# Layer-0 first projection as a three-term float32r product from tile 2 on, with the split halves stored in reused SBUF buffers and the TensorE, ScalarE and VectorE order of a slot rearranged

A Trainium2 kernel in raw Bass, reviewed for correctness before it was run.

## The reference

~~~python
import numpy as np
import jax
import jax.numpy as jnp
def _softmax(x, axis=-1):
    return jax.nn.softmax(x, axis=axis)
def _gelu(x):
    return jax.nn.gelu(x, approximate=True)
def _silu(x):
    return jax.nn.silu(x)
def _sigmoid(x):
    return jax.nn.sigmoid(x)
def _layernorm(x, axis=-1, eps=1e-05):
    m = jnp.mean(x, axis=axis, keepdims=True)
    v = jnp.var(x, axis=axis, keepdims=True)
    return (x - m) / jnp.sqrt(v + eps)
def _scatter_add(tgt, idx, src, axis=0):
    return tgt.at[idx].add(src)
def _segment_sum(src, seg, n):
    return jax.ops.segment_sum(src, seg, n)
kernel_name = 'mk_cond_resid_d2_seqx_r2_4dc504'
def setup_inputs(seed: int=0):
    np.random.seed(seed)
    _w = jnp.asarray
    def _rec_inputs():
        import jax
        import jax.numpy as jnp
        _rk = jax.random.key(seed)
        x = -7.109e-05 + 0.9999 * jax.random.normal(jax.random.fold_in(_rk, 1), (8, 1024, 512), jnp.float32)
        _lenS = 1024 - jax.random.randint(jax.random.fold_in(_rk, 7), (8,), 0, max(1, 1024 // 4) + 1, jnp.int32)
        _lenS2 = 1024 - jax.random.randint(jax.random.fold_in(_rk, 8), (8,), 0, max(1, 1024 // 4) + 1, jnp.int32)
        itok_B_0_8 = jax.random.randint(jax.random.fold_in(_rk, 11), (8,), 0, 9, jnp.int32)
        condB_tauraws = -5.74692 + 0.777674 * jax.random.normal(jax.random.fold_in(_rk, 12), (8,), jnp.float32)
        cond_256 = -0.000235209 + 0.019331 * jax.random.normal(jax.random.fold_in(_rk, 13), (8, 128), jnp.float32)
        condB_bn2 = jnp.zeros((8,), jnp.float32)
        cond_1024 = -4.10585e-05 + 0.0199478 * jax.random.normal(jax.random.fold_in(_rk, 15), (8, 512), jnp.float32)
        return (x, itok_B_0_8, condB_tauraws, cond_256, condB_bn2, cond_1024)
    x, itok_B_0_8, condB_tauraws, cond_256, condB_bn2, cond_1024 = _rec_inputs()
    def _L0_cond_setup():
        import jax, jax.numpy as jnp
        import numpy as np
        LN_EPS = 1e-05
        key = jax.random.key(seed)
        ks = jax.random.split(key, 8)
        B, S, H, A, L = (32, 1024, 512, 128, 10)
        return {'hidden_states': jax.random.normal(ks[0], (B, S, H), dtype=jnp.float32), 'language_ids': jax.random.randint(ks[1], (B,), 0, L, dtype=jnp.int64), 'W1': jax.random.normal(ks[2], (L, H, A), dtype=jnp.float32) * (1.0 / np.sqrt(H)), 'b1': jnp.zeros((L, A), dtype=jnp.float32), 'W2': jax.random.normal(ks[3], (L, A, H), dtype=jnp.float32) * (1.0 / np.sqrt(A)), 'b2': jnp.zeros((L, H), dtype=jnp.float32), 'gamma': jnp.ones((L, H), dtype=jnp.float32), 'beta': jnp.zeros((L, H), dtype=jnp.float32)}
    _L0_cond_all = _L0_cond_setup()
    _L0_cond_in = {k: v for k, v in _L0_cond_all.items() if k in ('W1', 'b1', 'W2', 'b2', 'gamma', 'beta')}
    del _L0_cond_all
    def _L1_cond_setup():
        import jax, jax.numpy as jnp
        import numpy as np
        import math
        B, T, E, D = (4, 1024, 512, 4)
        def _tau_init(t):
            a = 0.1 ** (1.0 / max(t - 1, 1))
            tt = -math.log(max(a, 1e-10))
            return math.log(math.exp(tt) - 1 + 1e-10)
        def causal_ema(b, tau_raw):
            alpha = jnp.exp(-jax.nn.softplus(tau_raw)).astype(b.dtype)
            def step(h, bt):
                h = alpha * h + bt
                return (h, h)
            h0 = jnp.zeros((b.shape[0], b.shape[2]), b.dtype)
            _, hs = jax.lax.scan(step, h0, jnp.swapaxes(b, 0, 1))
            return jnp.swapaxes(hs, 0, 1)
        key = jax.random.key(seed)
        ks = jax.random.split(key, 10)
        s = 0.02
        return {'x': jax.random.normal(ks[0], (B, T, E), jnp.float32), 'tau_ctx': jnp.float32(_tau_init(max(T // 2, 4))), 'tau_raws': jnp.array([_tau_init(max(T // 2 ** i, 2)) for i in range(D)], jnp.float32), 'Wg': jax.random.normal(ks[1], (E, 2 * E), jnp.float32) * s, 'bg': jnp.full((E,), -0.5, jnp.float32), 'Wn1': jax.random.normal(ks[2], (E // 4, E), jnp.float32) * s, 'bn1': jnp.zeros((E // 4,), jnp.float32), 'Wn2': jax.random.normal(ks[3], (D, E // 4), jnp.float32) * s, 'bn2': jnp.zeros((D,), jnp.float32), 'blend': jax.random.normal(ks[4], (D, E), jnp.float32) * s, 'Wsoma': jax.random.normal(ks[5], (E, E), jnp.float32) * s, 'bsoma': jnp.zeros((E,), jnp.float32), 'Wtemp': jax.random.normal(ks[6], (E, E), jnp.float32) * s, 'btemp': jnp.zeros((E,), jnp.float32), 'Wout': jax.random.normal(ks[7], (E, E), jnp.float32) * s, 'gamma': jnp.ones((E,), jnp.float32), 'beta': jnp.zeros((E,), jnp.float32)}
    _L1_cond_all = _L1_cond_setup()
    _L1_cond_in = {k: v for k, v in _L1_cond_all.items() if k in ('tau_ctx', 'Wg', 'bg', 'Wn1', 'bn1', 'Wsoma', 'bsoma', 'Wtemp', 'btemp', 'Wout', 'gamma', 'beta')}
    del _L1_cond_all
    return {'x': x, 'itok_B_0_8': itok_B_0_8, 'condB_tauraws': condB_tauraws, 'cond_256': cond_256, 'condB_bn2': condB_bn2, 'cond_1024': cond_1024, 'L0_cond_W1': _L0_cond_in['W1'], 'L0_cond_b1': _L0_cond_in['b1'], 'L0_cond_W2': _L0_cond_in['W2'], 'L0_cond_b2': _L0_cond_in['b2'], 'L0_cond_gamma': _L0_cond_in['gamma'], 'L0_cond_beta': _L0_cond_in['beta'], 'L1_cond_tau_ctx': _L1_cond_in['tau_ctx'], 'L1_cond_Wg': _L1_cond_in['Wg'], 'L1_cond_bg': _L1_cond_in['bg'], 'L1_cond_Wn1': _L1_cond_in['Wn1'], 'L1_cond_bn1': _L1_cond_in['bn1'], 'L1_cond_Wsoma': _L1_cond_in['Wsoma'], 'L1_cond_bsoma': _L1_cond_in['bsoma'], 'L1_cond_Wtemp': _L1_cond_in['Wtemp'], 'L1_cond_btemp': _L1_cond_in['btemp'], 'L1_cond_Wout': _L1_cond_in['Wout'], 'L1_cond_gamma': _L1_cond_in['gamma'], 'L1_cond_beta': _L1_cond_in['beta']}
def reference(x, itok_B_0_8, condB_tauraws, cond_256, condB_bn2, cond_1024, L0_cond_W1, L0_cond_b1, L0_cond_W2, L0_cond_b2, L0_cond_gamma, L0_cond_beta, L1_cond_tau_ctx, L1_cond_Wg, L1_cond_bg, L1_cond_Wn1, L1_cond_bn1, L1_cond_Wsoma, L1_cond_bsoma, L1_cond_Wtemp, L1_cond_btemp, L1_cond_Wout, L1_cond_gamma, L1_cond_beta):
    import jax
    import jax.numpy as jnp
    def _L0_cond_ref(hidden_states, language_ids, W1, b1, W2, b2, gamma, beta):
        import jax, jax.numpy as jnp
        import numpy as np
        LN_EPS = 1e-05
        w1 = W1[language_ids]
        w2 = W2[language_ids]
        h = jnp.einsum('bsh,bha->bsa', hidden_states, w1) + b1[language_ids][:, None, :]
        h = jax.nn.relu(h)
        adapted = jnp.einsum('bsa,bah->bsh', h, w2) + b2[language_ids][:, None, :]
        x = hidden_states + adapted
        mean = jnp.mean(x, axis=-1, keepdims=True)
        var = jnp.mean(jnp.square(x - mean), axis=-1, keepdims=True)
        normed = (x - mean) * jax.lax.rsqrt(var + LN_EPS)
        return normed * gamma[language_ids][:, None, :] + beta[language_ids][:, None, :]
    def _L1_cond_ref(x, tau_ctx, tau_raws, Wg, bg, Wn1, bn1, Wn2, bn2, blend, Wsoma, bsoma, Wtemp, btemp, Wout, gamma, beta):
        import jax, jax.numpy as jnp
        import numpy as np
        import math
        B, T, E, D = (4, 1024, 512, 4)
        def _tau_init(t):
            a = 0.1 ** (1.0 / max(t - 1, 1))
            tt = -math.log(max(a, 1e-10))
            return math.log(math.exp(tt) - 1 + 1e-10)
        def causal_ema(b, tau_raw):
            alpha = jnp.exp(-jax.nn.softplus(tau_raw)).astype(b.dtype)
            def step(h, bt):
                h = alpha * h + bt
                return (h, h)
            h0 = jnp.zeros((b.shape[0], b.shape[2]), b.dtype)
            _, hs = jax.lax.scan(step, h0, jnp.swapaxes(b, 0, 1))
            return jnp.swapaxes(hs, 0, 1)
        ctx = causal_ema(x, tau_ctx)
        gate_in = jnp.concatenate([x, ctx], axis=-1)
        wg = jax.nn.sigmoid(jnp.einsum('btc,ec->bte', gate_in, Wg) + bg)
        gated = x * wg
        h1 = jax.nn.gelu(jnp.einsum('btc,hc->bth', x, Wn1) + bn1, approximate=False)
        mod = 0.5 + jax.nn.sigmoid(jnp.einsum('bth,dh->btd', h1, Wn2) + bn2)
        traces = jax.vmap(lambda tau, m: causal_ema(gated * m[..., None], tau))(tau_raws, jnp.moveaxis(mod, -1, 0))
        blend_w = jax.nn.softmax(blend, axis=0)
        temporal = jnp.einsum('dbtc,dc->btc', traces, blend_w)
        gate = jax.nn.sigmoid(jnp.einsum('btc,ec->bte', temporal, Wtemp) + btemp)
        soma = jax.nn.gelu(jnp.einsum('btc,ec->bte', x, Wsoma) + bsoma, approximate=False)
        out = jnp.einsum('btc,ec->bte', soma * gate, Wout)
        mu = out.mean(-1, keepdims=True)
        var = out.var(-1, keepdims=True)
        return (out - mu) / jnp.sqrt(var + 1e-05) * gamma + beta
    x = x + _L0_cond_ref(x, itok_B_0_8, L0_cond_W1, L0_cond_b1, L0_cond_W2, L0_cond_b2, L0_cond_gamma, L0_cond_beta)
    x = x + _L1_cond_ref(x, L1_cond_tau_ctx, condB_tauraws, L1_cond_Wg, L1_cond_bg, L1_cond_Wn1, L1_cond_bn1, cond_256, condB_bn2, cond_1024, L1_cond_Wsoma, L1_cond_bsoma, L1_cond_Wtemp, L1_cond_btemp, L1_cond_Wout, L1_cond_gamma, L1_cond_beta)
    return x
_drawn_inputs = setup_inputs
def setup_inputs(seed=0):
    import zlib
    import numpy as np
    out = dict(_drawn_inputs(seed))
    spreads = {'condB_bn2': (0.0, 2.0),
     'L0_cond_b1': (0.0, 0.1),
     'L0_cond_b2': (0.0, 0.1),
     'L0_cond_gamma': (1.0, 0.2),
     'L0_cond_beta': (0.0, 0.1),
     'L1_cond_bg': (-0.5, 0.6),
     'L1_cond_bn1': (0.0, 2.0),
     'L1_cond_bsoma': (0.0, 0.1),
     'L1_cond_btemp': (0.0, 0.8),
     'L1_cond_gamma': (1.0, 0.2),
     'L1_cond_beta': (0.0, 0.1)}
    factors = {'condB_tauraws': 8.0, 'cond_256': 8.0, 'cond_1024': 28.323, 'L1_cond_Wn1': 8.0}
    for name, (base, spread) in spreads.items():
        noise = np.random.default_rng([zlib.crc32(name.encode()), seed]).standard_normal(out[name].shape)
        drawn = base * np.exp(spread * noise) if base else spread * noise
        out[name] = jnp.asarray(drawn.astype(out[name].dtype))
    for name, factor in factors.items():
        out[name] = (out[name] * factor).astype(out[name].dtype)
    return out
~~~

## The kernel before

This version passed the check below.

Parts that the change does not touch are left out, as marked.

~~~python
import concourse.bass as bass
from concourse import mybir
from contextlib import ExitStack
P = 128
BATCHES, SEQ, C = 8, 1024, 512
A = 128
D = 8
LANGS = 10
TOK = 512
TILES = BATCHES * SEQ // TOK
NB = TOK // P
NC = C // P
L = 32
NI = P // L
NQ = 4
NH = D // NQ
SPANS = TOK // L
LEVELS = 10
EPS = 1e-5
HC = C // 2
PIECES = NB * NH * 2
AT_DBITS = 0
AT_DMASK = AT_DBITS + 5 * L
AT_QBITS = AT_DMASK + L
AT_QMASK = AT_QBITS + 5 * 32
AT_TBITS = AT_QMASK + 32
AT_RBITS = AT_TBITS + 5 * L
AT_IMASK = AT_RBITS + 5
AT_EBITS = AT_IMASK + NI
AT_EMASK = AT_EBITS + 5
BITS = AT_EMASK + D
AL_JD, AL_Q, AL_ROW, AL_CTX = 0, 1, 3, 11
ALS = 12
def cond_resid_kernel(nc, x, xc, ids, w1, w2, b1, b2, g0, be0, wg, wn1, wsoma, wtemp, wout, wn2,
                      bg, g1, be1, cols, taus, bn2, blend, eye, bits, out):
    F = mybir.dt.float32
    R = mybir.dt.float32r
    ALU = mybir.AluOpType
    ACT = mybir.ActivationFunctionType
    AX = mybir.AxisListType
    out_tiles = out.rearrange("b (h t) c -> (b h) t c", t=TOK)
    ctx = ExitStack()
    with ctx:
        def sb(name, shape, dt=F):
            return ctx.enter_context(nc.sbuf_tensor(name, shape, dt))
        def sb_two_ways(name, shape):
            with nc.sbuf_tensor(f"{name}_f", shape, F) as plain:
                pass
            return plain, sb(f"{name}_r", shape, R)
        def bank(name):
            return ctx.enter_context(nc.psum_tensor(name, [P, 512], F))
        def sem(name):
            return ctx.enter_context(nc.semaphore(name))
# ... lines 54 to 69 left out
        W2_raw, W2_lo = sb_two_ways("W2", [P, C])
        W2 = [sb("W2_hi", [P, C], R), W2_lo]
        b2_row = sb("b2_row", [P, C])
        gamma0_row = sb("gamma0_row", [P, C])
        beta0_row = sb("beta0_row", [P, C])
        ident = sb("ident", [P, P])
        w_qs = sb("w_qs", [P, NH, C])
        w_jd = sb("w_jd", [P, C])
        Epow_raw, Epow_lo = sb_two_ways("Epow", [P, NB, P])
        Epow = [sb("Epow_hi", [P, NB, P], R), Epow_lo]
        Eend_raw, Eend_lo = sb_two_ways("Eend", [P, P])
        Eend = [sb("Eend_hi", [P, P], R), Eend_lo]
        grep = [sb(f"grep_{n}", [P, NI, C]) for n in range(2)]
        x_t = grep[0]
        xT = grep[1]
        x1_back = grep[1]
        hid, hid_lo = sb_two_ways("T_sb0", [P, C])
        T_sb1, hid_hi = sb_two_ways("T_sb1", [P, C])
        T_sb = [hid, T_sb1]
        x1 = [sb(f"x1_{n}", [P, NB, C]) for n in range(2)]
        x1T = [sb(f"x1T_{p}", [P, NC, TOK], R) for p in ("hi", "lo")]
        seq = [sb(f"seq_{p}", [P, NC, TOK], R) for p in ("hi", "lo")]
        Arep = sb("Arep", [P, NB * NI, NH, L])
        Bm = sb("Bm", [P, NB, NI, D])
        g, soma_hi = sb_two_ways("g", [P, NB, C])
        U = sb("U", [P, 4, NI, HC])
        res = U[:, 0:2, :, :].rearrange("p n i c -> p (n i c)").rearrange("p (b c) -> p b c", c=C)
        ema = U[:, 2:4, :, :].rearrange("p n i c -> p (n i c)").rearrange("p (n t) -> p n t", t=TOK)
        m_nat = U[:, 3, NI - 1, 0:NB * D].rearrange("p (b d) -> p b d", d=D)
        m_rep = U[:, 3, NI - 1, 64:64 + NB * NI * NH].rearrange("p (x h) -> p x h", h=NH)
        spare0, V_hi = sb_two_ways("V_hi", [P, C])
        spare1, V_lo = sb_two_ways("V_lo", [P, C])
        V = [V_hi, V_lo]
        soma, soma_lo = sb_two_ways("soma", [P, NC, TOK])
        stats = sb("stats", [P, 16 * NB])
        columns = sb("columns", [P, 11])
        col, alpha_ctx, b1_col = columns[:, 0:9], columns[:, 9:10], columns[:, 10:11]
        Wn2 = sb("Wn2", [P, D])
# ... lines 108 to 114 left out
        g_dram = nc.dram_tensor("g_blocks", [NB, P, C], F, kind="Internal").ap()
        x1_dram = nc.dram_tensor("x1_tiles", [2, P, NB * C], F, kind="Internal").ap()
# ... lines 117 to 146 left out
        names = {"h": 1, "temp": 4, "n1": 1, "soma": 4, "trx": 4, "tt": 4, "out": 4, "y": 4, "wg": 4,
                 "m": 1, "mrep": 1, "S": 1, "Uused": PIECES // 2, "T": 4, "carry": 1}
        full = {n: sem(f"{n}_full") for n in names}
        blend_spread = sem("blend_spread")
        split_hi = sem("split_hi")
        somahi_ready, w2hi_ready, hidhi_ready = sem("somahi_ready"), sem("w2hi_ready"), sem("hidhi_ready")
        somalo_ready, w2lo_ready, hidlo_ready = sem("somalo_ready"), sem("w2lo_ready"), sem("hidlo_ready")
        h_ready, gate_ready, h1_ready, soma_ready = sem("h_ready"), sem("gate_ready"), sem("h1_ready"), sem("soma_ready")
        msig_ready, sig_ready, x1hi_ready = sem("msig_ready"), sem("sig_ready"), sem("x1hi_ready")
        T_ready, thi_ready, out_copied, emahi_ready = sem("T_ready"), sem("thi_ready"), sem("out_copied"), sem("emahi_ready")
        scaled_ready, carry_ready = sem("scaled_ready"), sem("carry_ready")
        setup_exp = sem("setup_exp")
        split_lo = [sem(f"split_lo{n}") for n in range(6)]
        setup_step = sem("setup_step")
        blend_ready = sem("blend_ready")
        tablehi_ready, tablelo_ready = sem("tablehi_ready"), sem("tablelo_ready")
        Vhi_ready, Vlo_ready, carrylo_ready = sem("Vhi_ready"), sem("Vlo_ready"), sem("carrylo_ready")
        tables_ready = sem("tables_ready")
        sg_ready, ln1_step = sem("sg_ready"), sem("ln1_step")
        y_ready, ln0_step, x1_ready = sem("y_ready"), sem("ln0_step"), sem("x1_ready")
        m_pre, m_ready, Bm_ready, mrep_ready, A_ready = sem("m_pre"), sem("m_ready"), sem("Bm_ready"), sem("mrep_ready"), sem("A_ready")
        pre_ready, g_ready, U_ready, V_ready = sem("pre_ready"), sem("g_ready"), sem("U_ready"), sem("V_ready")
        ema_ready, last_kept, emalo_ready = sem("ema_ready"), sem("last_kept"), sem("emalo_ready")
        x1lo_ready, tlo_ready = sem("x1lo_ready"), sem("tlo_ready")
        last_var, last_centred = sem("last_var"), sem("last_centred")
# ... lines 172 to 175 left out
        def state_rows(tile):
            return slice(0, P - D if tile & 1 else P)
        def earlier_rows(tile):
            return slice(0, P if tile & 1 else P - D)
        def upto(per_tile, tile, j):
            return tile * per_tile + (j + 1)
        def parts_of(k):
            return 0 < k <= TILES, 0 <= k < TILES, 0 <= k + 1 < TILES
        def groups_of(k):
            has_prev, has_cur, has_next = parts_of(k)
            order = []
            if has_prev:
                order += [("temp", k - 1, 0), ("temp", k - 1, 1)]
            if has_next and k != 0:
                order += [("h", k + 1, 0)]
            if has_prev:
                order += [("temp", k - 1, 2), ("temp", k - 1, 3)]
            if has_next:
                order += [("y", k + 1, b) for b in range(NB)]
            if k == -1:
                order += [("h", 1, 0)]
            if has_prev:
                order += [("out", k - 1, b) for b in range(NB)]
            if has_cur:
                order += [("soma", k, 0)] + [("wg", k, b) for b in range(NB)]
                order += [("soma", k, 1), ("soma", k, 2), ("tt", k, 0), ("soma", k, 3)]
                order += [("tt", k, b) for b in range(1, NB)]
            if has_next:
                order += [("trx", k + 1, 2), ("trx", k + 1, 3)]
# ... lines 205 to 226 left out
        def _(sp):
            def load_language(batch):
                one = sp.value_load(lang[0:1, batch:batch + 1], min_val=0, max_val=LANGS - 1)
                sp.dma_start(W1[:, :, :], w1[bass.ds(one, 1)].rearrange("a (n p) m -> p (a n) m", p=P)).then_inc(ld_w1, 16)
                sp.dma_start(b1_col, b1[bass.ds(one, 1)].rearrange("a (p m) -> p (a m)", p=P)).then_inc(ld_w1, 16)
                sp.dma_start(W2_raw[:, :], w2[bass.ds(one, 1)].rearrange("a p m -> p (a m)")).then_inc(ld_w2, 16)
                sp.dma_start(b2_row[:, :], b2[bass.ds(one, 1)].to_broadcast([P, C])).then_inc(ld_b2, 16)
# ... lines 234 to 241 left out
            def load_xT(tile):
                sp.dma_start(xT[:, :, :], xc[tile].rearrange("(n p) t -> p n t", p=P)).then_inc(ld_xT, 16)
            def keep_x1(tile):
                sp.wait_ge(x1_ready, upto(4, tile, NB - 1))
# ... lines 246 to 272 left out
            def slot(k):
                has_prev, has_cur, has_next = parts_of(k)
                def repeat_spans(b):
                    sp.wait_ge(g_stored[b], 16 * upto(1, k, 0))
                    if b == 2:
                        sp.wait_ge(U_ready, upto(PIECES, k, 3))
                    elif b == 3:
                        sp.wait_ge(g_ready, upto(4, k, b))
# ... lines 281 to 283 left out
                    for q in range(NQ):
                        sp.dma_start(spans_of(k, b)[q * L:(q + 1) * L, :, :],
                                     g_dram[b].rearrange("(i s) c -> s i c", i=NI)).then_inc(spans_in(k, b)[0], 16)
                if has_prev:
                    if has_next:
                        if k & 1:
                            load_language((k + 1) // 2)
                        sp.wait_ge(U_ready, upto(PIECES, k - 1, PIECES // 2 - 1))
                        load_xT(k + 1)
                        sp.wait_ge(U_ready, upto(PIECES, k - 1, 3 * PIECES // 4 - 1))
                        load_x(k + 1)
                        sp.wait_ge(full["h"], upto(1, k + 1, 0))
                    else:
                        sp.wait_ge(U_ready, upto(PIECES, k - 1, PIECES // 2 - 1))
                    sp.dma_start(x1_back[:, :, :].rearrange("p b c -> p (b c)"), x1_dram[(k - 1) & 1]).then_inc(ld_back, 16)
                    for b in range(NB):
# ... lines 300 to 315 left out
        def _(pool):
            def split_low(n):
                hi, lo, raw = halves[n]
                nc.gpsimd.tensor_tensor(lo, raw, hi.bitcast(F), ALU.subtract).then_inc(split_lo[n], 1)
            nc.gpsimd.memset(minus_half, -0.5).then_inc(half_ready, 1)
            pool.wait_ge(half_ready, 1)
            def slot(k):
                has_prev, has_cur, has_next = parts_of(k)
                new = x1[(k + 1) & 1]
                if k == 1:
                    pool.wait_ge(U_ready, upto(PIECES, 0, PIECES - 1))
                    pool.wait_ge(split_hi, 6)
                    split_low(5)
                if has_next:
                    pool.wait_ge(ld_x, 16 * upto(1, k + 1, 0))
                    if k & 1:
                        pool.wait_ge(ld_b2, 16 * ((k + 1) // 2 + 1))
                    if has_prev:
                        pool.wait_ge(U_ready, upto(PIECES, k - 1, PIECES - 1))
                        pool.wait_ge(x1_stored, 16 * upto(1, k - 1, 0))
                    for b in range(NB):
                        nc.gpsimd.tensor_tensor(new[:, b, :], x_t[:, b, :], b2_row[:, :], ALU.add).then_inc(xb2_ready, 1)
                    if k & 1:
                        pool.wait_ge(ld_norm, 32 * ((k + 1) // 2 + 1))
                    elif k == 0:
                        pool.wait_ge(y_ready, upto(4, 1, NB - 1))
                    for b in range(NB):
                        pool.wait_ge(xb2_ready, upto(4, k + 1, b))
                        nc.gpsimd.tensor_tensor(x_t[:, b, :], x_t[:, b, :], beta0_row[:, :], ALU.add).then_inc(xbeta_ready, 1)
                if has_prev:
                    pool.wait_ge(ld_back, 16 * upto(1, k - 1, 0))
                    if k == 1:
                        pool.wait_ge(ld_rows, 16 * 4)
                    for b in range(NB):
                        nc.gpsimd.tensor_tensor(x1_back[:, b, :], x1_back[:, b, :], beta1_row[:, :], ALU.add).then_inc(x1b_ready, 1)
                if has_next:
                    pool.wait_ge(ln0_step, upto(13, k + 1, 8))
                    nc.gpsimd.tensor_tensor(rstd0, rstd0, minus_half, ALU.pow).then_inc(rstd0_ready, 1)
                    if not has_cur:
                        pool.wait_ge(split_hi, 2)
                        pool.wait_ge(x1_ready, upto(4, 0, NB - 1))
                        split_low(1)
                if has_prev and not has_cur:
                    for b in range(NB):
                        pool.wait_ge(last_var, b + 1)
                        nc.gpsimd.tensor_tensor(rstd1[:, b:b + 1], rstd1[:, b:b + 1], minus_half[:, b:b + 1],
                                                ALU.pow).then_inc(rstd1_ready, 1)
                elif has_prev:
                    pool.wait_ge(ln1_step, upto(13, k - 1, 8))
                    nc.gpsimd.tensor_tensor(rstd1, rstd1, minus_half, ALU.pow).then_inc(rstd1_ready, 1)
                    for b in range(NB):
                        pool.wait_ge(scaled_ready, upto(4, k - 1, b))
                        pool.wait_ge(x1b_ready, upto(4, k - 1, b))
                        nc.gpsimd.tensor_tensor(res[:, b, :], res[:, b, :], x1_back[:, b, :], ALU.add).then_inc(res_ready, 1)
            for k in range(-1, TILES + 1):
                slot(k)
        @block.scalar
        def _(act):
            def split(n):
                act.wait_ge(ld_split[n], 16)
                hi, lo, raw = halves[n]
                nc.scalar.activation(hi, raw, ACT.Identity).then_inc(split_hi, 1)
            def slot(k):
                has_prev, has_cur, has_next = parts_of(k)
                def soma_gelu(e):
                    act.wait_ge(full["soma"], upto(4, k, e))
                    nc.scalar.activation(soma[:, e, :], bank_of("soma", k, e)[:, :], ACT.Gelu,
                                         bias=col[:, 1 + e:2 + e]).then_inc(soma_ready, 1)
                def hidden_high(tile):
                    act.wait_ge(full["h"], upto(1, tile, 0))
                    ps = bank_of("h", tile, 0)
                    nc.scalar.activation(ps[:, :], ps[:, :], ACT.Relu, bias=b1_col).then_inc(h_ready, 1)
                    act.wait_ge(h_ready, upto(1, tile, 0))
                    if tile == 1:
                        act.wait_ge(full["y"], upto(4, 0, NB - 1))
                    nc.scalar.activation(hid_hi[:, :], ps[:, :], ACT.Identity).then_inc(hidhi_ready, 1)
                def x1_high(n):
                    act.wait_ge(full["trx"], upto(4, k + 1, n))
                    nc.scalar.activation(x1T[0][:, n, :], turned_bank(k + 1, n)[:, :], ACT.Identity).then_inc(x1hi_ready, 1)
                def trace_high(b):
                    act.wait_ge(full["tt"], upto(4, k, b))
                    nc.scalar.activation(seq[0][:, :, b * P:(b + 1) * P],
                                         bank_of("tt", k, b)[:, :].rearrange("p (n t) -> p n t", n=NC),
                                         ACT.Identity).then_inc(thi_ready, 1)
                def soma_gated(e):
                    ps = bank_of("temp", k - 1, e)
                    act.wait_ge(full["temp"], upto(4, k - 1, e))
                    nc.scalar.activation(ps[:, :], ps[:, :], ACT.Sigmoid, bias=col[:, 5 + e:6 + e]).then_inc(gate_ready, 1)
                    act.wait_ge(sg_ready, upto(4, k - 1, e))
                    nc.scalar.activation(soma_hi[:, e, :], ps[:, :], ACT.Identity).then_inc(somahi_ready, 1)
                if has_prev:
                    soma_gated(0)
                    soma_gated(1)
                if has_next:
                    if k & 1:
                        act.wait_ge(ld_w2, 16 * ((k + 1) // 2 + 1))
                        nc.scalar.activation(W2[0][:, :], W2_raw[:, :], ACT.Identity).then_inc(w2hi_ready, 1)
                    if k != 0:
                        hidden_high(k + 1)
                if has_prev:
                    soma_gated(2)
                    soma_gated(3)
                if has_cur:
                    for n in range(NC):
                        act.wait_ge(ema_ready, upto(4, k, n))
                        nc.scalar.activation(seq[0][:, n, :], ema[:, n, :], ACT.Identity).then_inc(emahi_ready, 1)
                    nc.scalar.activation(ema_last, ema[:, :, TOK - 1], ACT.Identity).then_inc(last_kept, 1)
                    act.wait_ge(full["n1"], upto(1, k, 0))
                    nc.scalar.activation(hid[:, :], inner_bank[:, :], ACT.Gelu, bias=col[:, 0:1]).then_inc(h1_ready, 1)
                if has_prev and has_cur:
                    for b in range(NB):
                        act.wait_ge(full["out"], upto(4, k - 1, b))
                        nc.scalar.activation(res[:, b, :], bank_of("out", k - 1, b)[:, :], ACT.Identity).then_inc(out_copied, 1)
                if has_prev and has_cur:
                    act.wait_ge(rstd1_ready, upto(1, k - 1, 0))
                    for b in range(NB):
                        act.wait_ge(ln1_step, upto(13, k - 1, 9 + b))
                        nc.scalar.activation(res[:, b, :], res[:, b, :], ACT.Identity, scale=rstd1[:, b:b + 1]).then_inc(scaled_ready, 1)
                if has_cur:
                    soma_gelu(0)
                def store_spans(b):
                    act.wait_ge(g_ready, upto(4, k, b))
                    nc.scalar.dma_start(g_dram[b], g[:, b, :]).then_inc(g_stored[b], 16)
                def open_gate(b):
                    act.wait_ge(pre_ready, upto(4, k, b))
                    nc.scalar.activation(g[:, b, :], g[:, b, :], ACT.Sigmoid).then_inc(sig_ready, 1)
                def states_high():
                    rows = state_rows(k)
                    act.wait_ge(V_ready, upto(1, k, 0))
                    nc.scalar.activation(V_hi[rows, :], smp[rows, :], ACT.Identity).then_inc(Vhi_ready, 1)
                def trace(b):
                    act.wait_ge(full["T"], upto(4, k, b))
                    nc.scalar.activation(T_sb[b % 2][:, :], Tp[b % 2][:, :], ACT.Identity).then_inc(T_ready, 1)
                if has_cur:
                    if k == 0:
                        split(4)
                        split(5)
                    open_gate(0)
                    act.wait_ge(m_pre, upto(1, k, 0))
                    nc.scalar.activation(m_nat, m_nat, ACT.Sigmoid).then_inc(msig_ready, 1)
                    if k == 0:
                        act.wait_ge(tables_ready, 1)
                        nc.scalar.activation(Epow[0][:, :, :], Epow_raw[:, :, :], ACT.Identity).then_inc(tablehi_ready, 1)
                        nc.scalar.activation(Eend[0][:, :], Eend_raw[:, :], ACT.Identity).then_inc(tablehi_ready, 1)
                    store_spans(0)
                    for b in range(1, NB):
# ... lines 462 to 473 left out
                    if not k & 1:
                        act.wait_ge(full["carry"], k // 2 + 1)
                        nc.scalar.activation(V_hi[96:128, :], smp[96:128, :], ACT.Identity).then_inc(carry_ready, 1)
                    if has_next:
                        soma_gelu(3)
# ... lines 479 to 488 left out
                if has_next:
                    for n in range(NC):
                        x1_high(n)
            act.wait_ge(ld_small, 96)
            nc.scalar.activation(alpha[:, 0, :], alpha[:, 0, :], ACT.Exp).then_inc(setup_exp, 1)
            act.wait_ge(blend_ready, 1)
            nc.scalar.activation(blend_c, blend_c, ACT.Exp).then_inc(setup_exp, 1)
            act.wait_ge(blend_spread, 1)
            for hh in range(NH):
                nc.scalar.activation(w_qs[:, hh, :], Tp[hh][:, :], ACT.Identity)
            nc.scalar.activation(w_jd[:, :], smp[:, :], ACT.Identity).then_inc(setup_exp, 1)
            for k in range(-1, TILES + 1):
                slot(k)
        @block.vector
        def _(dve):
# ... lines 504 to 508 left out
            V_ = nc.vector
# ... lines 510 to 570 left out
            def slot(k):
# ... lines 572 to 574 left out
                def x1_low(n):
                    dve.wait_ge(x1hi_ready, upto(4, k + 1, n))
                    V_.tensor_tensor(x1T[1][:, n, :], turned_bank(k + 1, n)[:, :], x1T[0][:, n, :].bitcast(F),
                                     ALU.subtract).then_inc(x1lo_ready, 1)
                def context(n):
                    if n == 0:
                        if has_cur:
                            dve.wait_ge(full["Uused"], upto(PIECES // 2, k, 6))
                        else:
                            dve.wait_ge(blend_spread, 1)
                    V_.tensor_tensor_scan(ema[:, n, :], alpha_ctx.to_broadcast([P, TOK]), turned_bank(k + 1, n)[:, :],
                                          0.0 if odd else ema_last[:, n:n + 1], ALU.mult, ALU.add).then_inc(ema_ready, 1)
                def trace_low(b):
                    dve.wait_ge(thi_ready, upto(4, k, b))
                    at = slice(b * P, (b + 1) * P)
                    V_.tensor_tensor(seq[1][:, :, at], bank_of("tt", k, b)[:, :].rearrange("p (n t) -> p n t", n=NC),
                                     seq[0][:, :, at].bitcast(F), ALU.subtract).then_inc(tlo_ready, 1)
                def soma_gated(e):
                    dve.wait_ge(gate_ready, upto(4, k - 1, e))
                    ps = bank_of("temp", k - 1, e)
                    V_.tensor_tensor(ps[:, :], ps[:, :], soma[:, e, :], ALU.mult).then_inc(sg_ready, 1)
                    dve.wait_ge(somahi_ready, upto(4, k - 1, e))
                    V_.tensor_tensor(soma_lo[:, e, :], ps[:, :], soma_hi[:, e, :].bitcast(F),
                                     ALU.subtract).then_inc(somalo_ready, 1)
                def hidden_low(tile):
                    dve.wait_ge(hidhi_ready, upto(1, tile, 0))
                    V_.tensor_tensor(hid_lo[:, :], bank_of("h", tile, 0)[:, :], hid_hi[:, :].bitcast(F),
                                     ALU.subtract).then_inc(hidlo_ready, 1)
                def context_low():
                    for n in range(NC):
                        dve.wait_ge(emahi_ready, upto(4, k, n))
                        V_.tensor_tensor(seq[1][:, n, :], ema[:, n, :], seq[0][:, n, :].bitcast(F), ALU.subtract).then_inc(emalo_ready, 1)
                if has_prev:
                    soma_gated(0)
                    soma_gated(1)
                if has_next:
                    if k & 1:
                        dve.wait_ge(w2hi_ready, (k + 1) // 2 + 1)
                        V_.tensor_tensor(W2[1][:, :], W2_raw[:, :], W2[0][:, :].bitcast(F),
                                         ALU.subtract).then_inc(w2lo_ready, 1)
                    if k != 0:
                        hidden_low(k + 1)
                if has_prev:
                    soma_gated(2)
                    soma_gated(3)
                def output_statistics(b):
                    dve.wait_ge(out_copied, upto(4, k - 1, b))
                    V_.bn_stats(stats1[:, b, :], res[:, b, :]).then_inc(ln1_step, 1)
                def output_centred():
                    for b in range(NB):
                        dve.wait_ge(ln1_step, upto(13, k - 1, b))
                        V_.bn_aggr(mv1[:, b, :], stats1[:, b, :]).then_inc(ln1_step, 1)
                    dve.wait_ge(ln1_step, upto(13, k - 1, 7))
                    V_.tensor_scalar(rstd1, mv1[:, :, 1], EPS, None, ALU.add).then_inc(ln1_step, 1)
                    for b in range(NB):
                        V_.scalar_tensor_tensor(res[:, b, :], res[:, b, :], mv1[:, b, 0:1], gamma1_row[:, :],
                                                ALU.subtract, ALU.mult).then_inc(ln1_step, 1)
                def last_output_centred(b):
                    ps = bank_of("out", k - 1, b)
                    at = 13 * (k - 1) + 2 * b
                    dve.wait_ge(full["out"], upto(4, k - 1, b))
                    V_.bn_stats(stats1[:, b, :], ps[:, :]).then_inc(ln1_step, 1)
                    dve.wait_ge(ln1_step, at + 1)
                    V_.bn_aggr(mv1[:, b, :], stats1[:, b, :]).then_inc(ln1_step, 1)
                    dve.wait_ge(ln1_step, at + 2)
                    V_.tensor_scalar(rstd1[:, b:b + 1], mv1[:, b, 1:2], EPS, None, ALU.add).then_inc(last_var, 1)
                    V_.scalar_tensor_tensor(res[:, b, :], ps[:, :], mv1[:, b, 0:1], gamma1_row[:, :],
                                            ALU.subtract, ALU.mult).then_inc(last_centred, 1)
                def last_output(b):
                    dve.wait_ge(rstd1_ready, TILES - 1 + b + 1)
# ... lines 645 to 670 left out
                def input_centred(b):
                    if b == 0 and k & 1:
                        dve.wait_ge(ld_norm, 32 * ((k + 1) // 2 + 1))
                    V_.scalar_tensor_tensor(new[:, b, :], new[:, b, :], mv0[:, b, 0:1], gamma0_row[:, :],
                                            ALU.subtract, ALU.mult).then_inc(ln0_step, 1)
                def layer_input(b):
                    if b == 0:
# ... lines 678 to 743 left out
                if has_cur:
# ... lines 745 to 775 left out
                    if k == 0:
                        split(4)
                        dve.wait_ge(tablehi_ready, 2)
                        V_.tensor_tensor(Epow[1][:, :, :], Epow_raw[:, :, :], Epow[0][:, :, :].bitcast(F),
                                         ALU.subtract).then_inc(tablelo_ready, 1)
                        V_.tensor_tensor(Eend[1][:, :], Eend_raw[:, :], Eend[0][:, :].bitcast(F),
                                         ALU.subtract).then_inc(tablelo_ready, 1)
                    dve.wait_ge(A_ready, upto(1, k, 0))
                    products(0, 0, 0)
# ... lines 785 to 822 left out
        def _(pe):
            def product(dst, lhsT, rhs, steps, signal):
                for n in range(steps):
                    last = nc.tensor.matmul(dst, lhsT(n), rhs(n), start=(n == 0), stop=(n == steps - 1))
                last.then_inc(full[signal], 1)
            def split_product(dst, lhsT, rhs, steps, begin=0, first=True, final=True):
                for n in range(begin, steps):
                    for m, (a, b) in enumerate(((0, 0), (0, 1), (1, 0))):
# ... lines 831 to 833 left out
            def slot(k):
# ... lines 835 to 841 left out
                        if has_cur:
                            pe.wait_ge(T_ready, upto(4, k, NB - 1))
                        else:
                            pe.wait_ge(setup_exp, 3)
                    if n == 0:
                        pe.wait_ge(x1_ready, upto(4, k + 1, NB - 1))
                    for b in range(NB):
                        last = nc.tensor.transpose(ps[:, b * P:(b + 1) * P], x1[odd ^ 1][:, b, n * P:(n + 1) * P], ident[:, :])
                    last.then_inc(full["trx"], 1)
                def hidden(tile):
                    ps = free_bank(pe, "h", tile, 0)
                    pe.wait_ge(ld_xT, 16 * upto(1, tile, 0))
                    if tile % 2 == 0:
                        pe.wait_ge(ld_w1, 32 * (tile // 2 + 1))
                    product(ps[:, :], lambda n: W1[:, n, :], lambda n: xT[:, n, :], NC, "h")
                def temporal_gate(e):
                    ps = free_bank(pe, "temp", k - 1, e)
                    if e == 0:
                        pe.wait_ge(tlo_ready, upto(4, k - 1, NB - 1))
                        if k == 1:
                            pe.wait_ge(split_lo[4], 1)
                    at = slice(e * P, (e + 1) * P)
                    split_product(ps[:, :], lambda a, n: Wtemp[a][:, n, at], lambda a, n: seq[a][:, n, :],
                                  NC).then_inc(full["temp"], 1)
                def soma_begun(e):
                    ps = free_bank(pe, "soma", k, e)
                    at = slice(e * P, (e + 1) * P)
                    split_product(ps[:, :], lambda a, n: Wsoma[a][:, n, at], lambda a, n: x1T[a][:, n, :],
                                  NC // 2, final=False)
                def soma_ended(e):
                    at = slice(e * P, (e + 1) * P)
                    split_product(bank_of("soma", k, e)[:, :], lambda a, n: Wsoma[a][:, n, at], lambda a, n: x1T[a][:, n, :],
                                  NC, begin=NC // 2, first=False).then_inc(full["soma"], 1)
                def soma_of(e):
                    soma_begun(e)
                    soma_ended(e)
                if has_prev:
                    temporal_gate(0)
                    temporal_gate(1)
                if has_next and k != 0:
                    hidden(k + 1)
                if has_prev:
                    temporal_gate(2)
                    temporal_gate(3)
                if has_next:
                    pe.wait_ge(hidlo_ready, upto(1, k + 1, 0))
                    if odd:
                        pe.wait_ge(w2lo_ready, (k + 1) // 2 + 1)
                    halves_of_h = (hid_hi, hid_lo)
                    for b in range(NB):
                        ps = free_bank(pe, "y", k + 1, b)
                        split_product(ps[:, :], lambda a, n: halves_of_h[a][:, b * P:(b + 1) * P],
                                      lambda a, n: W2[a][:, :], 1).then_inc(full["y"], 1)
                if k == -1:
                    hidden(1)
                if has_cur:
                    pe.wait_ge(ema_ready, upto(4, k, 0))
                    if k == 0:
                        pe.wait_ge(split_lo[0], 1)
                    pe.wait_ge(x1lo_ready, upto(4, k, NC - 1))
                    split_product(inner_bank[:, :], lambda a, n: Wn1[a][:, n, :], lambda a, n: x1T[a][:, n, :],
                                  NC).then_inc(full["n1"], 1)
                gated = (soma_hi, soma_lo)
                def output_begun(b, steps):
                    ps = free_bank(pe, "out", k - 1, b)
                    return split_product(ps[:, :], lambda a, n: gated[a][:, n, b * P:(b + 1) * P],
                                         lambda a, n: Wout[a][:, n, :], steps, final=(steps == NC))
                def output_ended(b):
                    split_product(bank_of("out", k - 1, b)[:, :], lambda a, n: gated[a][:, n, b * P:(b + 1) * P],
                                  lambda a, n: Wout[a][:, n, :], NC, begin=NC - 1, first=False).then_inc(full["out"], 1)
                if has_prev and not has_cur:
                    pe.wait_ge(somalo_ready, upto(4, k - 1, NC - 2))
                    output_begun(0, NC - 1)
                    output_begun(1, NC - 1)
# ... lines 916 to 920 left out
                elif has_prev:
                    pe.wait_ge(somalo_ready, upto(4, k - 1, NC - 1))
                    if k == 1:
                        pe.wait_ge(split_lo[5], 1)
                    for b in range(NB):
                        output_begun(b, NC).then_inc(full["out"], 1)
                def value_gate(b):
# ... lines 928 to 930 left out
                    if b == 0:
                        pe.wait_ge(emalo_ready, upto(4, k, NC - 1))
                        if k == 0:
                            pe.wait_ge(split_lo[3], 1)
                    split_product(ps[:, :], lambda a, n: seq[a][:, n, at], lambda a, n: Wg[a][:, NC + n, :], NC,
                                  first=False).then_inc(full["wg"], 1)
# ... lines 937 to 964 left out
                def within_spans(b, hh):
# ... lines 966 to 972 left out
                    for c in range(2):
                        n = 4 * b + 2 * hh + c
                        pe.wait_ge(U_ready, upto(PIECES, k, n))
                        at = slice(c * HC, (c + 1) * HC)
                        for i in range(NI):
# ... lines 978 to 1076 left out
def kernel(x, itok_B_0_8, condB_tauraws, cond_256, condB_bn2, cond_1024, L0_cond_W1, L0_cond_b1, L0_cond_W2,
# ... lines 1078 to 1106 left out
    args = {n: nc.dram_tensor(f"in_{n}", a.shape, mybir.dt.from_np(a.dtype), kind="ExternalInput").ap()
            for n, a in arrays.items()}
    out = nc.dram_tensor("out", (BATCHES, SEQ, C), mybir.dt.float32, kind="ExternalOutput").ap()
# ... lines 1110 to 1113 left out
~~~

## The change

The hidden projection `W1.T @ x` was a plain fp32 product. From tile 2 on, both operands are split into float32r high and low halves and multiplied with `split_product`, like the other layers. No SBUF is added: the W1 halves live in `Arep`, the high half of x in `U[:, 0:2]`, and the low half of x overwrites `xT` in place. ScalarE makes the high halves and GpSimd the low ones while TensorE runs all four temporal gates; the modulation product then fills the wait for the ReLU.

~~~diff
--- before.py
+++ after.py
@@ -78,9 +78,10 @@
         Epow_raw, Epow_lo = sb_two_ways("Epow", [P, NB, P])
         Epow = [sb("Epow_hi", [P, NB, P], R), Epow_lo]
         Eend_raw, Eend_lo = sb_two_ways("Eend", [P, P])
         Eend = [sb("Eend_hi", [P, P], R), Eend_lo]
-        grep = [sb(f"grep_{n}", [P, NI, C]) for n in range(2)]
+        grep_1, xT_lo = sb_two_ways("grep_1", [P, NI, C])
+        grep = [sb("grep_0", [P, NI, C]), grep_1]
         x_t = grep[0]
         xT = grep[1]
         x1_back = grep[1]
         hid, hid_lo = sb_two_ways("T_sb0", [P, C])
@@ -88,12 +89,14 @@
         T_sb = [hid, T_sb1]
         x1 = [sb(f"x1_{n}", [P, NB, C]) for n in range(2)]
         x1T = [sb(f"x1T_{p}", [P, NC, TOK], R) for p in ("hi", "lo")]
         seq = [sb(f"seq_{p}", [P, NC, TOK], R) for p in ("hi", "lo")]
-        Arep = sb("Arep", [P, NB * NI, NH, L])
+        Arep, W1_parts = sb_two_ways("Arep", [P, NB * NI, NH, L])
+        W1_split = W1_parts[:, :, :, :].rearrange("p x h t -> p (x h t)").rearrange("p (a n m) -> p a n m", a=2, n=NC)
         Bm = sb("Bm", [P, NB, NI, D])
         g, soma_hi = sb_two_ways("g", [P, NB, C])
-        U = sb("U", [P, 4, NI, HC])
+        U, U_rounded = sb_two_ways("U", [P, 4, NI, HC])
+        xT_hi = U_rounded[:, 0:2, :, :].rearrange("p n i c -> p (n i c)").rearrange("p (b c) -> p b c", c=C)
         res = U[:, 0:2, :, :].rearrange("p n i c -> p (n i c)").rearrange("p (b c) -> p b c", c=C)
         ema = U[:, 2:4, :, :].rearrange("p n i c -> p (n i c)").rearrange("p (n t) -> p n t", t=TOK)
         m_nat = U[:, 3, NI - 1, 0:NB * D].rearrange("p (b d) -> p b d", d=D)
         m_rep = U[:, 3, NI - 1, 64:64 + NB * NI * NH].rearrange("p (x h) -> p x h", h=NH)
@@ -155,8 +158,10 @@
         msig_ready, sig_ready, x1hi_ready = sem("msig_ready"), sem("sig_ready"), sem("x1hi_ready")
         T_ready, thi_ready, out_copied, emahi_ready = sem("T_ready"), sem("thi_ready"), sem("out_copied"), sem("emahi_ready")
         scaled_ready, carry_ready = sem("scaled_ready"), sem("carry_ready")
         setup_exp = sem("setup_exp")
+        w1hi_ready, xThi_ready = sem("w1hi_ready"), sem("xThi_ready")
+        w1lo_ready, xTlo_ready = sem("w1lo_ready"), sem("xTlo_ready")
         split_lo = [sem(f"split_lo{n}") for n in range(6)]
         setup_step = sem("setup_step")
         blend_ready = sem("blend_ready")
         tablehi_ready, tablelo_ready = sem("tablehi_ready"), sem("tablelo_ready")
@@ -184,13 +189,11 @@
         def groups_of(k):
             has_prev, has_cur, has_next = parts_of(k)
             order = []
             if has_prev:
-                order += [("temp", k - 1, 0), ("temp", k - 1, 1)]
+                order += [("temp", k - 1, e) for e in range(NC)]
             if has_next and k != 0:
                 order += [("h", k + 1, 0)]
-            if has_prev:
-                order += [("temp", k - 1, 2), ("temp", k - 1, 3)]
             if has_next:
                 order += [("y", k + 1, b) for b in range(NB)]
             if k == -1:
                 order += [("h", 1, 0)]
@@ -325,8 +328,16 @@
                 if k == 1:
                     pool.wait_ge(U_ready, upto(PIECES, 0, PIECES - 1))
                     pool.wait_ge(split_hi, 6)
                     split_low(5)
+                if has_next and k >= 1:
+                    pool.wait_ge(w1hi_ready, k)
+                    nc.gpsimd.tensor_tensor(W1_split[:, 1, :, :], W1[:, :, :], W1_split[:, 0, :, :].bitcast(F),
+                                            ALU.subtract).then_inc(w1lo_ready, 1)
+                    for n in range(NC):
+                        pool.wait_ge(xThi_ready, upto(4, k - 1, n))
+                        nc.gpsimd.tensor_tensor(xT_lo[:, n, :], xT[:, n, :], xT_hi[:, n, :].bitcast(F),
+                                                ALU.subtract).then_inc(xTlo_ready, 1)
                 if has_next:
                     pool.wait_ge(ld_x, 16 * upto(1, k + 1, 0))
                     if k & 1:
                         pool.wait_ge(ld_b2, 16 * ((k + 1) // 2 + 1))
@@ -402,26 +413,36 @@
                     act.wait_ge(full["temp"], upto(4, k - 1, e))
                     nc.scalar.activation(ps[:, :], ps[:, :], ACT.Sigmoid, bias=col[:, 5 + e:6 + e]).then_inc(gate_ready, 1)
                     act.wait_ge(sg_ready, upto(4, k - 1, e))
                     nc.scalar.activation(soma_hi[:, e, :], ps[:, :], ACT.Identity).then_inc(somahi_ready, 1)
+                if has_next and k >= 1:
+                    act.wait_ge(full["Uused"], upto(PIECES // 2, k - 1, PIECES // 2 - 1))
+                    if k & 1:
+                        act.wait_ge(ld_w1, 32 * ((k + 1) // 2 + 1))
+                    nc.scalar.activation(W1_split[:, 0, :, :], W1[:, :, :], ACT.Identity).then_inc(w1hi_ready, 1)
+                    act.wait_ge(ld_xT, 16 * upto(1, k + 1, 0))
+                    for n in range(NC):
+                        nc.scalar.activation(xT_hi[:, n, :], xT[:, n, :], ACT.Identity).then_inc(xThi_ready, 1)
                 if has_prev:
                     soma_gated(0)
                     soma_gated(1)
                 if has_next:
                     if k & 1:
                         act.wait_ge(ld_w2, 16 * ((k + 1) // 2 + 1))
                         nc.scalar.activation(W2[0][:, :], W2_raw[:, :], ACT.Identity).then_inc(w2hi_ready, 1)
-                    if k != 0:
-                        hidden_high(k + 1)
                 if has_prev:
                     soma_gated(2)
                     soma_gated(3)
+                if has_next and k != 0:
+                    hidden_high(k + 1)
                 if has_cur:
                     for n in range(NC):
                         act.wait_ge(ema_ready, upto(4, k, n))
                         nc.scalar.activation(seq[0][:, n, :], ema[:, n, :], ACT.Identity).then_inc(emahi_ready, 1)
                     nc.scalar.activation(ema_last, ema[:, :, TOK - 1], ACT.Identity).then_inc(last_kept, 1)
                     act.wait_ge(full["n1"], upto(1, k, 0))
+                    if has_next:
+                        act.wait_ge(full["y"], upto(4, k + 1, NB - 1))
                     nc.scalar.activation(hid[:, :], inner_bank[:, :], ACT.Gelu, bias=col[:, 0:1]).then_inc(h1_ready, 1)
                 if has_prev and has_cur:
                     for b in range(NB):
                         act.wait_ge(full["out"], upto(4, k - 1, b))
@@ -611,13 +632,13 @@
                     if k & 1:
                         dve.wait_ge(w2hi_ready, (k + 1) // 2 + 1)
                         V_.tensor_tensor(W2[1][:, :], W2_raw[:, :], W2[0][:, :].bitcast(F),
                                          ALU.subtract).then_inc(w2lo_ready, 1)
-                    if k != 0:
-                        hidden_low(k + 1)
                 if has_prev:
                     soma_gated(2)
                     soma_gated(3)
+                if has_next and k != 0:
+                    hidden_low(k + 1)
                 def output_statistics(b):
                     dve.wait_ge(out_copied, upto(4, k - 1, b))
                     V_.bn_stats(stats1[:, b, :], res[:, b, :]).then_inc(ln1_step, 1)
                 def output_centred():
@@ -850,11 +871,24 @@
                     last.then_inc(full["trx"], 1)
                 def hidden(tile):
                     ps = free_bank(pe, "h", tile, 0)
                     pe.wait_ge(ld_xT, 16 * upto(1, tile, 0))
-                    if tile % 2 == 0:
-                        pe.wait_ge(ld_w1, 32 * (tile // 2 + 1))
-                    product(ps[:, :], lambda n: W1[:, n, :], lambda n: xT[:, n, :], NC, "h")
+                    if tile < 2:
+                        if tile == 0:
+                            pe.wait_ge(ld_w1, 32)
+                        product(ps[:, :], lambda n: W1[:, n, :], lambda n: xT[:, n, :], NC, "h")
+                    else:
+                        pe.wait_ge(w1lo_ready, tile - 1)
+                        pe.wait_ge(xTlo_ready, upto(4, tile - 2, NC - 1))
+                        split_product(ps[:, :], lambda a, n: W1_split[:, a, n, :], lambda a, n: (xT_hi, xT_lo)[a][:, n, :],
+                                      NC).then_inc(full["h"], 1)
+                def modulation_begun():
+                    pe.wait_ge(ema_ready, upto(4, k, 0))
+                    if k == 0:
+                        pe.wait_ge(split_lo[0], 1)
+                    pe.wait_ge(x1lo_ready, upto(4, k, NC - 1))
+                    split_product(inner_bank[:, :], lambda a, n: Wn1[a][:, n, :], lambda a, n: x1T[a][:, n, :],
+                                  NC).then_inc(full["n1"], 1)
                 def temporal_gate(e):
                     ps = free_bank(pe, "temp", k - 1, e)
                     if e == 0:
                         pe.wait_ge(tlo_ready, upto(4, k - 1, NB - 1))
@@ -875,15 +909,14 @@
                 def soma_of(e):
                     soma_begun(e)
                     soma_ended(e)
                 if has_prev:
-                    temporal_gate(0)
-                    temporal_gate(1)
+                    for e in range(NC):
+                        temporal_gate(e)
                 if has_next and k != 0:
                     hidden(k + 1)
-                if has_prev:
-                    temporal_gate(2)
-                    temporal_gate(3)
+                if has_prev and has_cur:
+                    modulation_begun()
                 if has_next:
                     pe.wait_ge(hidlo_ready, upto(1, k + 1, 0))
                     if odd:
                         pe.wait_ge(w2lo_ready, (k + 1) // 2 + 1)
@@ -893,15 +926,10 @@
                         split_product(ps[:, :], lambda a, n: halves_of_h[a][:, b * P:(b + 1) * P],
                                       lambda a, n: W2[a][:, :], 1).then_inc(full["y"], 1)
                 if k == -1:
                     hidden(1)
-                if has_cur:
-                    pe.wait_ge(ema_ready, upto(4, k, 0))
-                    if k == 0:
-                        pe.wait_ge(split_lo[0], 1)
-                    pe.wait_ge(x1lo_ready, upto(4, k, NC - 1))
-                    split_product(inner_bank[:, :], lambda a, n: Wn1[a][:, n, :], lambda a, n: x1T[a][:, n, :],
-                                  NC).then_inc(full["n1"], 1)
+                if has_cur and not has_prev:
+                    modulation_begun()
                 gated = (soma_hi, soma_lo)
                 def output_begun(b, steps):
                     ps = free_bank(pe, "out", k - 1, b)
                     return split_product(ps[:, :], lambda a, n: gated[a][:, n, b * P:(b + 1) * P],
~~~

## The check

The check is the build for the chip, then a run in the instruction-level simulator with its race detector on. The run must end, and the outputs must be finite and agree with the reference within bounds. The ways it can end:

A. it passes
B. a data race: two accesses to the same memory (SBUF, PSUM or DRAM) that nothing orders, a PSUM bank conflict among them
C. a semaphore race: a wait that different increments can meet, or an increment or clear that is not ordered with a wait and can change what the wait sees
D. deadlock or hang: instructions wait on each other for ever, whether the build finds the cycle, the simulator stops, or the run times out
E. NaN or inf turns up in an output or on the way
F. wrong values: finite, but they differ from the reference by more than the check allows
G. a read of memory that was never written or still holds another tile's data, or an access out of bounds
H. the build refuses the kernel: no space, an operand or instruction that the hardware rules do not allow, or a check of the builder such as low-precision accumulation
I. the chip stops the program with an error

## The review, before the run

The largest risk is reuse of live buffers, so each alias comes first.

**`Arep` / `W1_split`.**
- Size: 16·2·32 = 1024 floats = 2·4·128, so the view fits.
- ScalarE writes after `act.wait_ge(full["Uused"], upto(PIECES // 2, k - 1, PIECES // 2 - 1))`, which is 8k. All span matmuls of tile k-1 are then finished, and so are the products feeding them.
- GpSimd writes the low half after `w1hi_ready`.
- The next `Arep` fill needs the sigmoid of m and so comes late in slot k. If VectorE makes it, `hidden_low(k+1)` precedes it. That waits on `hidhi_ready`, which follows ScalarE's wait on `full["h"]`, so TensorE has finished reading the halves.
- The fill itself is not shown.

**`U[:, 0:2]` / `xT_hi`.**
- Size: 2·4·256 = 2048 = 4·512.
- The same `Uused` wait covers the old pieces. The earlier store of `res` had to finish before those pieces were written.
- The next writer is ScalarE's copy of `out` into `res`, after `hidden_high` on the same engine.
- `ema`, `m_nat` and `m_rep` lie in slots 2 and 3, which are untouched.

**`grep_1` / `xT_lo`.**
- ScalarE waits on `ld_xT`. GpSimd overwrites row n only after `xThi_ready` for n, so no read of the original remains.
- SP loads `x1_back` after `full["h"]`, which follows `xTlo_ready`.
- The in-place elementwise subtract stays in its own partitions, so independent Q7 progress is harmless.

**W1 itself.** It is now read by ScalarE and GpSimd. `load_language` in odd slot k follows SP's wait on `full["h"]` for tile k in slot k-1, which is behind `w1lo_ready`. In even slots the same language is split again, as it must be, because `Arep` was refilled.

**Counts.**
- Slot 1 gives `w1hi_ready` = 1, and tile 2 waits for `tile - 1` = 1.
- `xThi_ready` and `xTlo_ready` reach 4 in slot 1, and the wait is `upto(4, 0, 3)` = 4.
- `ld_w1` is 64 at k = 1 (two languages of 32).
- `ld_xT` is 48 for tile 2.
- Slots 15 and 16 have no next tile and skip both sides.
- Tiles 0 and 1 keep the fp32 path.

**`hid` / `hid_lo`.** Moving n1 ahead of y removes the implicit order that protected `hid_lo` from the GELU. The added `act.wait_ge(full["y"], upto(4, k + 1, NB - 1))` restores it. `hid_hi` is next written by `trace(1)`, after T.

**PSUM.**
- `groups_of` and the TensorE program both use temp 0–3, h, y. Only three positions are permuted, so `free_bank` computes the new predecessors.
- n1 into `inner_bank` now runs without first waiting on `hidlo_ready`. The old slot 15 already ran four temps and then n1 with only the `ema_ready` and `x1lo_ready` waits, right after a slot with a carry. That passing run supports the new position.

**Deadlock.**
- ScalarE's new leading waits need `Uused` of tile k-1 and SP's load, and neither needs slot k of ScalarE.
- GpSimd produces `xTlo` before it waits on `ld_back`, so SP's `full["h"]` wait closes no cycle.
- The wait on y needs temp and h consumers that ScalarE and VectorE reach earlier.
- `hidden_high` and `hidden_low` moved together behind the four gates, matching TensorE.

**Build and numerics.**
- `sb_two_ways`, float32r writes by ScalarE and GpSimd, and `.bitcast(F)` are already used elsewhere.
- Every float32r matmul operand here is written as float32r. Operand slices are [128,128] and [128,512].
- Output is one 512-column fp32 bank, the limit given by the Trainium skill's "PSUM — Partial Sum Buffer" page.
- The dropped lo·lo term is negligible and is dropped in the other layers too.
- Four more semaphores fit easily.

**Least trusted place:** the lifetime of `Arep`, because its writer and its matmul readers are outside the shown code.

Chances: A 85%, B 6%, C 1%, D 3%, E 0.5%, F 2%, G 1%, H 1%, I 0.5%.

Forecast: A

## The result

The version passed the check. It also gave the right result on a Trainium2 chip.

## An earlier try

An earlier version of this change deadlocked:

~~~text
DeadlockException: Deadlock detected!
simulate(): machine quiescent with 24 timeline(s) still parked — deadlock:
  core 0 I-1017: parked on SemWait { wait: SyncWait { sync_type: semaphore, id: 183, ant_name: Some("ln0_step"), wait_mode: sem_ge_imm, wait_value: Some(35), wait_reg: None }, receive_overhead_ns: 35 }
  core 0 I-1019: parked on DeviceAcquire { device: Engine { engine: Pool, component: WAIT_STAGE }, role: OTHER, parts: DeviceParts { mask: 65535, mode: 0 } }
  core 0 I-1021: parked on DeviceAcquire { device: Engine { engine: Pool, component: WAIT_STAGE }, role: OTHER, parts: DeviceParts { mask: 65535, mode: 0 } }
  core 0 I-166: parked on SemWait { wait: SyncWait { sync_type: semaphore, id: 204, ant_name: Some("res_ready"), wait_mode: sem_ge_imm, wait_value: Some(1), wait_reg: None }, receive_overhead_ns: 0 }
  core 0 I-1803: parked on SemWait { wait: SyncWait { sync_type: semaphore, id: 180, ant_name: Some("sg_ready"), wait_mode: sem_ge_imm, wait_value: Some(3), wait_reg: None }, receive_overhead_ns: 8 }
  core 0 I-1805: parked on DeviceAcquire { device: Engine { engine: Activation, component: WAIT_STAGE }, role: OTHER, parts: DeviceParts { mask: 65535, mode: 0 } }
[cut]
~~~

From that version to this one:

~~~diff
--- before.py
+++ after.py
@@ -417,26 +417,29 @@
                 if has_next and k >= 1:
                     act.wait_ge(full["Uused"], upto(PIECES // 2, k - 1, PIECES // 2 - 1))
                     if k & 1:
                         act.wait_ge(ld_w1, 32 * ((k + 1) // 2 + 1))
                     nc.scalar.activation(W1_split[:, 0, :, :], W1[:, :, :], ACT.Identity).then_inc(w1hi_ready, 1)
                     act.wait_ge(ld_xT, 16 * upto(1, k + 1, 0))
                     for n in range(NC):
                         nc.scalar.activation(xT_hi[:, n, :], xT[:, n, :], ACT.Identity).then_inc(xThi_ready, 1)
                 if has_prev:
-                    for e in range(NC):
-                        soma_gated(e)
+                    soma_gated(0)
+                    soma_gated(1)
                 if has_next:
                     if k & 1:
                         act.wait_ge(ld_w2, 16 * ((k + 1) // 2 + 1))
                         nc.scalar.activation(W2[0][:, :], W2_raw[:, :], ACT.Identity).then_inc(w2hi_ready, 1)
-                    if k != 0:
-                        hidden_high(k + 1)
+                if has_prev:
+                    soma_gated(2)
+                    soma_gated(3)
+                if has_next and k != 0:
+                    hidden_high(k + 1)
                 if has_cur:
                     for n in range(NC):
                         act.wait_ge(ema_ready, upto(4, k, n))
                         nc.scalar.activation(seq[0][:, n, :], ema[:, n, :], ACT.Identity).then_inc(emahi_ready, 1)
                     nc.scalar.activation(ema_last, ema[:, :, TOK - 1], ACT.Identity).then_inc(last_kept, 1)
                     act.wait_ge(full["n1"], upto(1, k, 0))
                     if has_next:
                         act.wait_ge(full["y"], upto(4, k + 1, NB - 1))
                     nc.scalar.activation(hid[:, :], inner_bank[:, :], ACT.Gelu, bias=col[:, 0:1]).then_inc(h1_ready, 1)
~~~

## Which parts matter

Each of these was run through the same check:

- the change without its part at lines 329 to 414 (from `if has_next:`) of the kernel before: failed with a data race ("RaceCondition: Single-core race (core 0) / READ(ring0) without proper synchronization with prior op WRITE(ring0) which is Activation instruction #9, but this READ is only synchronized with Activation instructions through #7. / Prior Instruction I-1551 : ACT Activation wait:S[h_full]>=1 out=[dt.float32@ring0_set:[[512, 128], [1, 512]]] in=[dt.float32@ring0_set:[[512, 128], [1, 512]], dt.float32@columns_set+10:[[11, 128], [1, 1]], 1, 0] func=ActivationFunctionType.Relu  update:S[h_ready]++1")
- the change without its part at lines 854 to 903 (from `if tile % 2 == 0:`) of the kernel before: read memory that it had not written, or went out of bounds ("RuntimeError: Attempt to read data for sbuf tensor grep_1_f (id: 42) accessed memory that's potentially conflicting with /   - grep_1_r (line 45, ")

## Why

**Gate order on ScalarE and VectorE.** The earlier try decides this place. Its ScalarE order in a slot was gates 0 to 3, then the W2 high half. VectorE's order was gates 0 and 1, then `dve.wait_ge(w2hi_ready, (k + 1) // 2 + 1)`, then gates 2 and 3.

At k = 1 ScalarE's gate 2 waits for `sg_ready` at `upto(4, 0, 2)` = 3, the printed parked value. The third increment comes from VectorE's gate 2, which stands behind a wait for `w2hi_ready` = 2. ScalarE's first W2 split ran at k = -1, and its second stood behind gate 3. Each engine therefore waits for the other.

VectorE's own parked line is not in the printed text; the code order gives it. The Pool wait `ln0_step` at 35 is `upto(13, 2, 8)`, also in slot 1. This version puts the W2 split back between gates 1 and 2, and both engines now have the same order: gates 0 and 1, W2, gates 2 and 3, hidden half.

**One hidden half per tile.** The run without lines 329 to 414 drops both split blocks. It also restores the old `hidden_high(k + 1)` while the moved call stays, so the function runs twice.

Counting ScalarE instructions gives five in setup, W2 as the sixth, ReLU as the seventh, the high half as the eighth and the second ReLU as the ninth. The second high half waits only for `h_ready` ≥ 1, which the seventh already gave. This matches "#9" and "through #7". That run stops at tile 0, before any split block (k >= 1), so it says nothing about the split's own waits.

**`xT` overwritten in place.** The run without lines 854 to 903 keeps the ScalarE and GpSimd splits and returns TensorE to the plain `xT` and to its old order of gates, hidden product and modulation product. The simulator refuses a read of `grep_1_f` that conflicts with `grep_1_r`.

The reader is not named. TensorE is the only engine whose code differs in that run. In the passing version GpSimd overwrites `xT` row n after `pool.wait_ge(xThi_ready, upto(4, k - 1, n))`, and TensorE waits for `xTlo_ready` at `upto(4, tile - 2, NC - 1)`. In a slot with a previous and a next tile, SP reloads the buffer as `x1_back` after `full["h"]`.

**`hid` and `hid_lo`.** They share bytes. With n1 issued before y, `full["n1"]` no longer implies that y has read `hid_lo`. The added `act.wait_ge(full["y"], upto(4, k + 1, NB - 1))` orders the GELU behind y. Without it the GELU could overwrite `hid_lo` under TensorE's reads (not run).

**`Arep` and `U[:, 0:2]`.** ScalarE writes its halves into both after `full["Uused"]` reaches 8k, which by its count means that the span products of tile k-1 have finished; the matmuls that signal it are not printed. In `U`, the next ScalarE write to `res` follows `hidden_high`, which waits on `full["h"]`. Omitting the `Uused` wait could let the halves overwrite operands in use, unless another wait, such as ScalarE's on `full["T"]` in the slot before, already gives that order (not run). The race detector's pass supports the order of the later `Arep` refill; no run isolates it.

**Counts.** At k = 1, `w1hi_ready` is 1, and tile 2 waits for `w1lo_ready` = `tile - 1` = 1. Each later slot up to 14 adds one to each side. A count one too high would have stalled TensorE, and one too low would have let that wait pass before the slot's own W1 subtract, leaving the order to the wait on `xTlo_ready`, which GpSimd signals after that subtract (neither run).

**Numerics.** The low half is the stored high half subtracted from the raw value, and three of the four partial products are kept. The pass shows the error is within bounds, but not by how much.

## On a chip

The result states that this version also gave the right result on a Trainium2 chip; nothing shown says how many runs that was, or whether other timings were met. By the code, each GpSimd split is an elementwise subtract within its own partitions. The Trainium skill's "GPSIMD Engine Reference" warns of unsynchronised reads across cores, and these splits do not depend on such a read.

## The review in hindsight

The forecast was right. What carried it was the buffer-by-buffer walk: the `Uused` wait before both reused regions, the row-wise `xThi_ready` wait before the in-place write, and the added wait on y, which the review correctly tied to `hid_lo`.

The deadlock paragraph had a real gap. It says "`hidden_high` and `hidden_low` moved together behind the four gates, matching TensorE." It never placed the W2 split among the gates. `sg_ready` runs from VectorE to ScalarE and `w2hi_ready` from ScalarE to VectorE. That pair was the cycle in the earlier try, and the order gates 0 and 1, W2, gates 2 and 3 on both engines removes it. The conclusion was right without that check.

A smaller flaw is the W1 line, "follows SP's wait on `full["h"]` for tile k in slot k-1". It holds for odd k from 3. At k = 1 the previous slot has no `has_prev`, so in the printed code that wait is not issued there. Tiles 0 and 1 still use the unchanged fp32 reads of W1, so this place was not made new by the change.

## What to carry to other kernels

When steps are reordered on one engine, write the new order of every engine it exchanges semaphores with side by side, and check each pair of semaphores that run in opposite directions. Here moving two gates ahead of the W2 split on ScalarE alone closed a cycle. When a step is moved, check that the old call is gone: a second call can meet its waits with the first call's increments and race. When a buffer is overwritten in place under a second name, every matmul that reads it after the overwrite and before the buffer is filled again must be moved to the new name together with it.
